# A change to a kernel

A Trainium2 kernel in Tile for eight cores. Each change is traced through the code before it is run; then its result is given, and at the end why.

## The inputs

From the reference program:

~~~python
kernel_name = 'mk_seq_postln_d2_jaxref_r8_6c1e16'
~~~

The reference program's inputs, by name, type and shape, before any split over the cores:

~~~text
L0_attn_x: bfloat16 [4, 512, 512]
L0_attn_A_log: bfloat16 [512, 16]
L0_attn_D: bfloat16 [512]
L0_attn_x_proj_w: bfloat16 [48, 512]
L0_attn_dt_proj_w: bfloat16 [512, 16]
L0_attn_dt_proj_b: bfloat16 [512]
L0_ffn_router_w: bfloat16 [512, 16]
L0_ffn_router_b: bfloat16 [16]
L0_ffn_router_bias: bfloat16 [16]
L0_ffn_ew1: bfloat16 [16, 512, 128]
L0_ffn_eb1: bfloat16 [16, 128]
L0_ffn_ew2: bfloat16 [16, 512, 128]
L0_ffn_eb2: bfloat16 [16, 128]
L0_ffn_ew3: bfloat16 [16, 128, 512]
L0_ffn_eb3: bfloat16 [16, 512]
L0_ffn_sw1: bfloat16 [512, 256]
L0_ffn_sb1: bfloat16 [256]
L0_ffn_sw2: bfloat16 [512, 256]
L0_ffn_sb2: bfloat16 [256]
L0_ffn_sw3: bfloat16 [256, 512]
L0_ffn_sb3: bfloat16 [512]
L1_attn_w_q: bfloat16 [512, 512]
L1_attn_w_k: bfloat16 [512, 512]
L1_attn_w_v: bfloat16 [512, 512]
L1_attn_w_o: bfloat16 [512, 512]
L1_ffn_w1: bfloat16 [1792, 512]
L1_ffn_w1_scale: bfloat16 [14, 4]
L1_ffn_w3: bfloat16 [1792, 512]
L1_ffn_w3_scale: bfloat16 [14, 4]
L1_ffn_w2: bfloat16 [512, 1792]
L1_ffn_w2_scale: bfloat16 [4, 14]
~~~

## The kernel

This version passes the check below. Parts that the changes do not touch are left out, as marked.

~~~python
import ml_dtypes
import numpy as np
import concourse.bass as bass
from concourse import mybir
from concourse.libnrt import PhysicalAddress, get_dma_mask_from_physical, logical_to_physical_core_id
F = mybir.dt.float32
B = mybir.dt.bfloat16
H = mybir.dt.float16
AL = mybir.AluOpType
AF = mybir.ActivationFunctionType
AX = mybir.AxisListType
PSUM = bass.MemoryType.PSUM
ET = mybir.EngineType
AB = ("core_a", "core_b")
ALLC = ("core_a", "core_b", "hbm")
GROUPS = [list(range(8))]
KG = ((0,), (1, 2), (3, 4), (5, 6, 7))
def input_shard_spec():
    return {
        "L0_attn_x": (AB, None, None),
        "L0_attn_A_log": ("hbm", None),
        "L0_attn_D": ("hbm",),
# ... lines 23 to 35 left out
def _peer(arm, f):
    r = arm.logical % 8
    ph = logical_to_physical_core_id(arm.logical - r + f(r), arm.node_id_4)
    pa = PhysicalAddress.from_phys(ph, node_id=arm.node_id_4)
    return r, pa, get_dma_mask_from_physical(int(arm) % 128, ph)
def kernel(tc, ins, outs):
# ... lines 42 to 53 left out
    with ExitStack() as ctx:
        P = ctx.enter_context(tc.tile_pool(name="persist", bufs=1))
        def sb(shape, dt=B, name=None, pool=P, **kw):
            return pool.tile(shape, dt, name=name, **kw)
# ... lines 58 to 60 left out
        idHt = sb([128, 128], H, "idH")
        nc.gpsimd.tensor_copy(idHt[:], ident)
        idH = idHt[:]
        tie = cst[:, 128:144]
# ... lines 65 to 71 left out
        S1cm = tc.tile_pool(name="s1", bufs=1)
        S1 = S1cm.__enter__()
        xt = sb([128, 4, 512], B, "xt", S1)
        for t in range(4):
            (nc.scalar if t % 2 else nc.sync).dma_start(out=xt[:, t, :], in_=ins["L0_attn_x"][0, t * 128 : (t + 1) * 128, :])
        wx = sb([48, 512], B, "wx", S1)
        nc.sync.dma_start(out=wx[:], in_=ins["L0_attn_x_proj_w"][:, :])
# ... lines 79 to 119 left out
        for q in range(4):
            s = slice(q * 4, q * 4 + 4)
            nc.sync.dma_start(out=ew1[:, s], in_=ins["L0_ffn_ew1"][s].rearrange("e (p k) i -> p e k i", k=4))
            nc.sync.dma_start(out=ew2[:, s], in_=ins["L0_ffn_ew2"][s].rearrange("e (p k) i -> p e k i", k=4))
        for a in range(2):
            cs = slice(a * 128, a * 128 + 128)
            nc.sync.dma_start(out=ew1[:, 16 + a], in_=ins["L0_ffn_sw1"][:, cs].rearrange("(p k) i -> p k i", k=4))
            nc.sync.dma_start(out=ew2[:, 16 + a], in_=ins["L0_ffn_sw2"][:, cs].rearrange("(p k) i -> p k i", k=4))
        ones_row = sb([1, 128], B, "ones_row")
        nc.vector.memset(ones_row[:], 1.0)
        nhalf = sb([128, 2], F, "nhalf")
        nc.gpsimd.memset(nhalf[:], -0.5)
        payA = sb([128, 1024], B, "payA")
        payF = sb([128, 2688], B, "payF")
# ... lines 134 to 136 left out
        KR = sb([128, 8, 258], H, "KR")
        VR = sb([128, 2, 32, 17], H, "VR")
        gat = [sb([128, 8, 512], B, "gat%d" % i) for i in range(2)]
        for g, eng in zip(gat, (nc.vector, nc.gpsimd)):
            eng.memset(g[:].rearrange("p r d -> p (r d)").bitcast(F), 0.0)
        cc = ctx.enter_context(
            tc.collective(replica_groups=GROUPS, shared_outs=[agA[:], agF[:], rbuf[:], VR[:], gat[0][:], gat[1][:], KR[:]], sems=10)
        )
        vb = sb([128, 4, 256], H, "vb")
        x1n = sb([128, 2, 512], H, "x1n")
        def ln_stats(pieces, name, eps=1e-5):
            st = sb([128, 2, 2, 6], F, name + "_st")
            mv = sb([128, 2, 2], F, name + "_mv")
            rs = sb([128, 2], F, name + "_rs")
            for i in range(len(pieces[0])):
                for tb, pcs in enumerate(pieces):
                    nc.vector.bn_stats(out=st[:, tb, i, :], in_=pcs[i])
            for tb, pcs in enumerate(pieces):
                nc.vector.bn_aggr(out=mv[:, tb, :], in_=st[:, tb, 0 : len(pcs), :].rearrange("p a b -> p (a b)"))
            nc.vector.tensor_scalar(out=rs[:], in0=mv[:, :, 1], scalar1=eps, scalar2=None, op0=AL.add)
            nc.gpsimd.tensor_tensor(out=rs[:], in0=rs[:], in1=nhalf[:], op=AL.pow)
            return mv, rs
        def layernorm1(v, dst, name):
            st = sb([128, 6], F, name + "_st")
            mv = sb([128, 2], F, name + "_mv")
            rs = sb([128, 1], F, name + "_rs")
            nc.vector.bn_stats(out=st[:], in_=v)
            nc.vector.bn_aggr(out=mv[:], in_=st[:])
            nc.vector.tensor_scalar(out=rs[:], in0=mv[:, 1:2], scalar1=1e-5, scalar2=None, op0=AL.add)
            nc.gpsimd.tensor_tensor(out=rs[:], in0=rs[:], in1=nhalf[:, 0:1], op=AL.pow)
            nc.vector.tensor_scalar(out=dst, in0=v, scalar1=mv[:, 0:1], scalar2=rs[:], op0=AL.subtract, op1=AL.mult)
        def layernorm(vs, dst, name, between=None):
            st = sb([128, 2, 6], F, name + "_st")
            mv = sb([128, 2, 2], F, name + "_mv")
            rs = sb([128, 2], F, name + "_rs")
            nb = sb([128, 2], F, name + "_nb")
            for tb, v in enumerate(vs):
                nc.vector.bn_stats(out=st[:, tb, :], in_=v)
                nc.vector.bn_aggr(out=mv[:, tb, :], in_=st[:, tb, :])
            nc.vector.tensor_scalar(out=rs[:], in0=mv[:, :, 1], scalar1=1e-5, scalar2=None, op0=AL.add)
            nc.gpsimd.tensor_tensor(out=rs[:], in0=rs[:], in1=nhalf[:], op=AL.pow)
            nc.vector.tensor_scalar(out=nb[:, 0:1], in0=mv[:, 1, 0:1], scalar1=-1.0, scalar2=None, op0=AL.mult)
            if between:
                between()
            nc.vector.tensor_scalar(out=dst[:, 0, :], in0=vs[0], scalar1=mv[:, 0, 0:1], scalar2=rs[:, 0:1], op0=AL.subtract, op1=AL.mult)
            nc.scalar.activation(out=nb[:, 1:2], in_=nb[:, 0:1], func=AF.Identity, scale=rs[:, 1:2])
            nc.scalar.activation(out=dst[:, 1, :], in_=vs[1], func=AF.Identity, scale=rs[:, 1:2], bias=nb[:, 1:2])
        with tc.tile_pool(name="ps1", bufs=1, space=PSUM) as PP:
            def tp_tile():
                return PP.tile([128, 1024], B, name="tp", tag="tp", bufs=2)
            xT = sb([128, 4, 512], B, "xT", S1)
            for t in range(4):
                tp = tp_tile()
                for k in range(4):
                    nc.tensor.transpose(tp[:, k * 128 : (k + 1) * 128], xt[:, t, k * 128 : (k + 1) * 128], ident)
                (nc.vector.tensor_copy if t % 2 == 0 else nc.scalar.copy)(
                    out=xT[:, :, t * 128 : (t + 1) * 128], in_=tp[:, 0:512].rearrange("p (k t) -> p k t", k=4)
                )
# ... lines 195 to 204 left out
            xps = PP.tile([128, 2, 512], F, name="xps", tag="bc", bufs=2)
            for t in range(4):
                for k in range(4):
                    nc.tensor.matmul(
                        xps[0:48, 0, t * 128 : (t + 1) * 128], wxT[:, k, :], xT[:, k, t * 128 : (t + 1) * 128],
                        start=(t == 0 and k == 0), stop=(t == 3 and k == 3), skip_group_check=True,
                    )
            xhi = sb([48, 512], H, "xhi", S1)
            xlo = sb([16, 512], H, "xlo", S1)
            nc.scalar.copy(out=xhi[:], in_=xps[0:48, 0, :])
            nc.vector.tensor_tensor(out=xlo[0:16, :], in0=xps[0:16, 0, :], in1=xhi[0:16, :], op=AL.subtract)
            dtps = PP.tile([128, 2, 512], F, name="dtps", tag="bc", bufs=2)
            for b in range(2):
# ... lines 218 to 230 left out
            diagD = sb([128, 2, 128], H, "diagD", S1)
            nc.gpsimd.tensor_scalar(out=dtbf[:, 1, :], in0=dtbf[:, 1, :], scalar1=1.0, scalar2=1.0 / 64, op0=AL.add, op1=AL.mult)
            for b in range(2):
                nc.gpsimd.tensor_scalar(out=diagD[:, b, :], in0=ident, scalar1=dtbf[:, 1, b : b + 1], scalar2=None, op0=AL.mult)
            selB = sb([48, 48], H, "selB", S1)
            nc.gpsimd.tensor_scalar(out=selB[:], in0=ident[0:48, 0:48], scalar1=1.0 / 64, scalar2=None, op0=AL.mult)
            accs = [PP.tile([128, 2, 256], F, name="acc%d" % i, tag="acc%d" % i) for i in range(2)]
            for t in range(4):
                for b in range(2):
                    nc.tensor.matmul(
                        accs[t // 2][:, t % 2, b * 128 : (b + 1) * 128], xo[:, b, t * 128 : (t + 1) * 128], diagD[:, b, :],
                        start=(t % 2 == 0 and b == 0), stop=False, skip_group_check=True,
                    )
            dAs = []
            for i in range(3):
                d = sb([128, 2, 512], F, "dA%d" % i, S1)
                nc.gpsimd.memset(d[:, :, 0:1], 0.0)
                dAs.append(d)
            hs, cs, POOLHC = {}, {}, (2, 6, 10)
            def outer(n):
                hc = S1.tile([128, 2, 512], H, name="hc", tag="hc", bufs=3)
                for lo, hi in ((0, 4),) if n < 15 else ((0, 2), (2, 4)):
                    ts = slice(lo * 128, hi * 128)
                    (nc.gpsimd if n in POOLHC else nc.vector).tensor_tensor(
                        out=hc[:, :, ts], in0=hs[n][:, :, ts], in1=cs[n][:, 1:2, ts].to_broadcast([128, 2, hi * 128 - lo * 128]), op=AL.mult
                    )
                    for t in range(lo, hi):
                        for b in range(2):
                            nc.tensor.matmul(
                                accs[t // 2][:, t % 2, b * 128 : (b + 1) * 128], hc[:, b, t * 128 : (t + 1) * 128], idH,
                                start=False, stop=(n == 15 and t % 2 == 1 and b == 1), skip_group_check=True,
                            )
            sch = ctx.enter_context(ExitStack())
# ... lines 264 to 266 left out
            for n in range(16):
# ... lines 268 to 270 left out
                bc = PP.tile([128, 2, 512], F, name="bc", tag="bc", bufs=2)
                for w in range(2):
                    r = 16 + 16 * w + n
                    nc.tensor.matmul(bc[:, w, :], (idH[0:48] if w else selB)[:, r : r + 1].to_broadcast([48, 128]), xhi[:], start=True, stop=True)
                bcs = S1.tile([128, 2, 512], H, name="bcs", tag="bcs", bufs=5)
                cs[n] = bcs
                (nc.scalar.copy if n else nc.vector.tensor_copy)(out=bcs[:], in_=bc[:])
                if n == 0:
                    for b in range(2):
                        nc.vector.tensor_tensor(out=u[:, b, :], in0=dt[:, b, :], in1=xo[:, b, :], op=AL.mult)
                dBx = S1.tile([128, 2, 512], H, name="dBx", tag="dBx", bufs=4)
                (nc.gpsimd if n else nc.vector).tensor_tensor(out=dBx[:], in0=u[:], in1=bcs[:, 0:1, :].to_broadcast([128, 2, 512]), op=AL.mult)
                h = S1.tile([128, 2, 512], H, name="h", tag="h", bufs=4)
                hs[n] = h
# ... lines 285 to 287 left out
                )
                if n - 1 not in POOLHC and n:
                    outer(n - 1)
                if n - 3 in POOLHC:
# ... lines 292 to 301 left out
                if n in (5, 6, 7):
                    w = n - 5
                    tp = tp_tile()
                    for i in range(7):
                        src = w2n[:, i * 128 : (i + 1) * 128] if w == 2 else (w1n, w3n)[w][:, i, :]
                        nc.tensor.transpose(tp[:, i * 128 : (i + 1) * 128], src, ident)
                    nc.scalar.copy(out=payF[:, w * 896 : (w + 1) * 896], in_=tp[:, 0:896])
# ... lines 309 to 317 left out
            for hf in range(2):
                (nc.scalar.copy if hf else nc.vector.tensor_copy)(out=vb[:, hf * 2 : hf * 2 + 2, :], in_=accs[hf][:])
            for arm in tc.SwitchCoreId([ET.Pool]):
                r, pa, mask = _peer(arm, lambda r: r ^ 1)
# ... lines 322 to 326 left out
            for tb in range(2):
                for src, off in ((own[tb], hb_v * 256), (rbuf[:, tb, :], (1 - hb_v) * 256)):
                    nc.vector.tensor_scalar(
                        out=x1n[:, tb, bass.ds(off, 256)], in0=src, scalar1=mv[:, tb, 0:1], scalar2=rs[:, tb : tb + 1],
                        op0=AL.subtract, op1=AL.mult,
                    )
            for i in range(9):
                fill = PP.tile([128, 512], F, name="fill", tag="tp", bufs=2)
                nc.tensor.matmul(fill[:], idH, vb[:, 0:2, :].rearrange("p a c -> p (a c)"), start=True, stop=True)
            sch.close()
        S1cm.__exit__(None, None, None)
        def transpose_x(PPool, xn, dst, strided, tag="tpx"):
            for tb in range(2):
                tp = PPool.tile([128, 4, 128], H, name="tpx", tag=tag, bufs=2)
                for k in range(4):
                    src = xn[:, tb, :].rearrange("t (p k) -> t p k", k=4)[:, :, k] if strided else xn[:, tb, k * 128 : (k + 1) * 128]
                    nc.tensor.transpose(tp[:, k, :], src, idH)
                (nc.vector.tensor_copy if tb else nc.scalar.copy)(out=dst[:, :, tb * 128 : (tb + 1) * 128], in_=tp[:])
        Q0 = ctx.enter_context(tc.tile_pool(name="q0", bufs=1))
        x2n = sb([128, 2, 512], H, "x2n", Q0)
        x2T = sb([128, 2, 4, 128], H, "x2T", Q0)
        x3n = sb([128, 2, 512], H, "x3n", Q0)
        x3T = sb([128, 4, 256], H, "x3T", Q0)
        qkp = sb([128, 8, 1024], B, "qkp", Q0)
        with tc.tile_pool(name="m", bufs=1) as M, tc.tile_pool(name="psm", bufs=1, space=PSUM) as PP:
            ew3 = sb([128, 18, 512], B, "ew3", M)
            nc.vector.tensor_copy(ew3[:, 0:17:4, 0:1], rbuf[:, 0, 0:5].unsqueeze(2))
            nc.sync.dma_start(out=ew3[:, 16:18], in_=ins["L0_ffn_sw3"][:, :].rearrange("(a p) o -> p a o", p=128))
            for q in range(4):
                nc.sync.dma_start(out=ew3[:, q * 4 : q * 4 + 4], in_=ins["L0_ffn_ew3"][q * 4 : q * 4 + 4].rearrange("e p o -> p e o"))
            x1T = sb([128, 4, 256], H, "x1T", M)
            nc.gpsimd.memset(qkp[:].rearrange("p g f -> p (g f)").bitcast(F), 0.0)
            for g in range(8):
                nc.gpsimd.tensor_copy(
                    out=qkp[:, g, :].bitcast(F).rearrange("p (a c) -> p a c", c=16)[:, :, 0:8],
                    in_=agA[:, g, 0:512].bitcast(F).rearrange("p (a c) -> p a c", c=8),
                )
            nc.gpsimd.tensor_tensor(
                out=payF[:].rearrange("p (w i c) -> p (w i) c", w=3, c=128), in0=payF[:].rearrange("p (w i c) -> p (w i) c", w=3, c=128),
                in1=wsc[:].rearrange("p w i -> p (w i)").unsqueeze(2).to_broadcast([128, 21, 128]), op=AL.mult,
            )
            inc = cc.remote_dma_broadcast_einops(agF[:], payF[:], remote_sem=cc.sems[2], repeat="R p f -> S p R f")
            cc.wait_inc(cc.sems[2], inc, acquire=[agF[:]])
            sch2.close()
            gT = sb([17, 256], H, "gT", M)
            nc.vector.memset(gT[:], 1.0)
            gm = sb([128, 2, 8], F, "gm", M)
            nc.vector.memset(gm[:], -1e30)
            WORK = [ET.PE, ET.Activation, ET.DVE]
            def load_ids(lo, hi, top):
                _, v = nc.values_load_multi_w_load_instructions(ids[0:1, lo:hi], engines=WORK, min_val=0, max_val=top, skip_runtime_bounds_check_because="sorted expert numbers and their count lie in range by construction")
                return v
            def expert_mm(e):
                static = isinstance(e, int)
                hps = PP.tile([128, 2, 256], F, name="hps", tag="hps", bufs=2)
                for w, W in enumerate((ew1, ew2)):
                    for k in range(4):
                        lhs = W[:, e, k, :] if static else W[:, bass.ds(e, 1), k, :].rearrange("p a i -> p (a i)")
                        nc.tensor.matmul(hps[:, w, :], lhs, x1T[:, k, :], start=(w == 0 and k == 0), stop=(w == 1 and k == 3), skip_group_check=True)
                return hps
            def expert_up(e, hps):
                static = isinstance(e, int)
                if static:
                    b1, b2 = bcol[:, 32 + e - 16 : 33 + e - 16], bcol[:, 34 + e - 16 : 35 + e - 16]
                    w3 = ew3[:, e, :]
                else:
                    b1, b2 = bcol[:, bass.ds(e, 1)], bcol[:, bass.ds(e + 16, 1)]
                    w3 = ew3[:, bass.ds(e, 1), :].rearrange("p a o -> p (a o)")
                s = M.tile([128, 256], F, name="s", tag="s", bufs=3)
                nc.scalar.activation(out=s[:], in_=hps[:, 0, :], func=AF.Silu, bias=b1)
                hg = M.tile([128, 256], B if static else F, name="hg", tag="hg%d" % static, bufs=4)
                nc.vector.scalar_tensor_tensor(out=hg[:], in0=hps[:, 1, :], scalar=b2, in1=s[:], op0=AL.add, op1=AL.mult)
                if not static:
                    gbs = PP.tile([128, 2, 256], F, name="gb", tag="gb", bufs=2)
                    nc.tensor.matmul(gbs[:, 0, :], idH[0:16, bass.ds(e, 1)].to_broadcast([16, 128]), gT[0:16, :], start=True, stop=True)
                    hg2 = M.tile([128, 256], B, name="hg2", tag="hg2", bufs=4)
# ... lines 403 to 405 left out
            def expert_down(hg, w3, last=False, more=False):
                for tb in range(2):
                    nc.tensor.matmul(yps[tb][:], hg[:, tb * 128 : (tb + 1) * 128], w3, start=False, stop=last, skip_group_check=more)
            def expert(e, last=False, more=False):
                expert_down(*expert_up(e, expert_mm(e)), last, more)
            def keep_busy(n):
                for i in range(n):
                    fill = PP.tile([128, 4, 128], H, name="tpx", tag="tpx", bufs=2)
                    nc.tensor.matmul(fill[:].rearrange("p a b -> p (a b)").bitcast(F), idH, x1n[:, 0, 0:256], start=True, stop=True)
            with tc.manual_schedule(engines={ET.DVE, ET.PE}):
                transpose_x(PP, x1n, x1T, True)
                lg = PP.tile([128, 2, 16], F, name="lg", tag="gb", bufs=2)
                for tb in range(2):
                    for k in range(4):
                        nc.tensor.matmul(lg[:, tb, :], x1T[:, k, tb * 128 : (tb + 1) * 128], rw[:, k, :], start=(tb == 0 and k == 0), stop=False, skip_group_check=True)
                    nc.tensor.matmul(lg[:, tb, :], ones_row[:], rb[:], start=False, stop=(tb == 1), skip_group_check=True)
                yps = [PP.tile([128, 512], F, name="y%d" % tb, tag="y%d" % tb) for tb in range(2)]
                for tb in range(2):
                    nc.tensor.matmul(yps[tb][:], idH, x1n[:, tb, :], start=True, stop=False)
                h16, h17 = expert_mm(16), expert_mm(17)
                keep_busy(6)
                mx = sb([128, 2], F, "mx", M)
                nc.vector.reduce_max(out=mx[:], in_=lg[:], axis=AX.X)
                ee = sb([128, 2, 16], F, "ee", M)
                nc.vector.tensor_tensor(out=ee[:], in0=lg[:], in1=mx[:].unsqueeze(2).to_broadcast([128, 2, 16]), op=AL.subtract)
                nc.scalar.activation(out=ee[:], in_=ee[:], func=AF.Exp)
                sm = sb([128, 2], F, "sm", M)
# ... lines 433 to 458 left out
                cps = PP.tile([128, 2, 256], F, name="gb", tag="gb", bufs=2)
# ... lines 460 to 474 left out
                tp = PP.tile([128, 4, 128], H, name="tpx", tag="tpx", bufs=2)
# ... lines 476 to 479 left out
                nc.vector.tensor_scalar(out=ids[:, 16:17], in0=nus[:], scalar1=1.0 / 32, scalar2=None, op0=AL.mult)
                keep_busy(3)
                e6 = load_ids(0, 6, 15)
                h0 = expert_mm(e6[0])
                g16, g17 = expert_up(16, h16), expert_up(17, h17)
                nc.vector.match_replace(out=key[:], in_to_replace=vals[:, 0:8], in_values=key[:], imm_value=-100.0)
                nc.vector.max(out=vals[:, 8:16], in_=key[:])
                nc.vector.tensor_scalar(out=ids[:, 8:16], in0=vals[:, 8:16].bitcast(mybir.dt.int32), scalar1=31, scalar2=None, op0=AL.bitwise_and)
                up = expert_up(e6[0], h0)
                expert_down(*g16)
                expert_down(*g17)
                for tb in range(2):
                    nc.tensor.matmul(yps[tb][:], gT[:, tb * 128 : (tb + 1) * 128], eb3x[:], start=False, stop=False)
                for i, e in enumerate(e6[1:]):
                    hp = expert_mm(e)
                    expert_down(*up)
                    up = expert_up(e, hp)
                keep_busy(5)
                (nused,) = load_ids(16, 17, 16)
                expert_down(*up, True)
            with tc.If(nused > 6):
                for i, e in enumerate(load_ids(6, 10, 15)):
                    expert(e, i == 3, True)
                with tc.If(nused > 10):
                    for i, e in enumerate(load_ids(10, 16, 15)):
                        expert(e, i == 5, True)
            for i in range(7):
                fill = PP.tile([128, 2, 256], F, name="hps", tag="hps", bufs=2)
                nc.tensor.matmul(fill[:].rearrange("p a b -> p (a b)"), ident, ew3[:, i, :], start=True, stop=True)
            layernorm([yps[tb][:] for tb in range(2)], x2n, "ln2")
        agVO = agA[:].rearrange("p (m s2) f -> p m s2 f", s2=2)
        with tc.tile_pool(name="a", bufs=1) as A, tc.tile_pool(name="psa", bufs=1, space=PSUM) as PP:
            KO = sb([128, 8, 258], H, "KO", A)
            VO = sb([128, 2, 32, 17], H, "VO", A)
            nc.gpsimd.memset(KO[:, :, 256:258], 0.0)
            nc.gpsimd.memset(VO[:, :, :, 16:17], 1.0)
            at = sb([128, 2, 512], H, "at", A)
            aT = sb([128, 4, 256], H, "aT", A)
            shf = sb([128, 1], F, "shf", A)
            nc.gpsimd.memset(shf[:], 70.0)
            rcpall = sb([128, 8, 8], F, "rcpall", A)
            warm = sb([128, 1], F, "warm", A)
            Qp, Qa, pos, pts, sq, spare = {}, {}, {}, {}, {}, {}
            def bank(tag="prj"):
                return PP.tile([128, 512], F, name="prj", tag=tag, bufs=2 if tag == "po" else 1)
            def keep_busy(g, n):
                nc.tensor.matmul(spare[g][:, 0:n], selH, qkp[:, 0, 0:n], start=True, stop=True, skip_group_check=True)
            def pair_send(dst, src, sem):
                for arm in tc.SwitchCoreId([ET.Pool]):
                    r, pa, mask = _peer(arm, lambda r: r ^ 1)
                    cc.remote_dma(dst, src, remote_sem=cc.sems[sem], pid=pa.pnc, routing_id=pa.rid, dma_engine_mask=mask)
                cc.wait_inc(cc.sems[sem], bin(mask).count("1"), acquire=[dst])
            def send_k(m):
                lo, hi = KG[m][0], KG[m][-1] + 1
                pair_send(KR[:, lo:hi, :].rearrange("p a c -> p (a c)"), KO[:, lo:hi, :].rearrange("p a c -> p (a c)"), (3, 6, 7, 8)[m])
            def keys(g, kb, pr=slice(0, 128)):
                T, cs = (KO, KR)[kb // 2], slice((kb % 2) * 128, (kb % 2) * 128 + 128)
                return T[pr, g, cs]
            def proj_q(g, ps, act=False):
                for k in range(4):
                    nc.tensor.matmul(ps, qkp[:, g, k * 128 : (k + 1) * 128], x2T[:, :, k, :], start=(k == 0), stop=(k == 3))
                Qp[g] = A.tile([128, 256], H, name="Qp", tag="Qp", bufs=4)
                if act:
                    nc.scalar.mul(out=Qp[g][:], in_=ps, mul=0.25)
                else:
                    nc.vector.tensor_scalar(out=Qp[g][:], in0=ps, scalar1=0.25, scalar2=None, op0=AL.mult)
            def square_q(g, act=False):
                sq[g] = A.tile([128, 256], B, name="sqq", tag="sqq", bufs=3)
                if act:
                    nc.scalar.activation(out=sq[g][:], in_=Qp[g][:], func=AF.Square)
                else:
                    nc.gpsimd.tensor_tensor(out=sq[g][:], in0=Qp[g][:], in1=Qp[g][:], op=AL.mult)
            def proj_k(gs, ps):
                for i, g in enumerate(gs):
                    for k in range(4):
                        nc.tensor.matmul(
                            ps[:, i * 256 : (i + 1) * 256], qkp[:, g, 512 + k * 128 : 640 + k * 128], x2T[:, :, k, :],
                            start=(i == 0 and k == 0), stop=(i == len(gs) - 1 and k == 3), skip_group_check=True,
                        )
            def own(gs):
                return KO[:, gs[0] : gs[0] + len(gs), 0:256]
            def evac_k(gs, ps):
                nc.vector.tensor_scalar(out=own(gs), in0=ps[:, 0 : 256 * len(gs)].rearrange("p (i c) -> p i c", c=256), scalar1=indc[:], scalar2=None, op0=AL.add)
            def square_k(src, n, act=False):
                t = A.tile([128, 512], B, name="sqk", tag="sqk", bufs=3)
                o = t[:, 0 : 256 * n].rearrange("p (i c) -> p i c", c=256)
                if act:
                    nc.scalar.activation(out=o, in_=src, func=AF.Square)
                else:
                    nc.gpsimd.tensor_tensor(out=o, in0=src, in1=src, op=AL.mult)
                return t[:, 0 : 256 * n]
            def norms_k(sqt, dst, ps):
                n = sqt.shape[1]
                nc.tensor.matmul(ps[:, 0:n], selH, sqt, start=True, stop=True)
                nc.vector.tensor_reduce(out=dst, in_=ps[:, 0:n].rearrange("p (i c) -> p i c", c=256), axis=AX.X, op=AL.max)
            def kmax(gs, T=None):
                return (T or KO)[:].bitcast(B)[:, gs[0] : gs[0] + len(gs), 256]
            km0 = sb([128, 2], F, "km0", A)
            def bound(g, nq=None):
                if nq is None:
                    nq = bank("mx")[:, 0:256]
                    nc.tensor.matmul(nq, selH, sq[g][:], start=True, stop=True)
                km = A.tile([128, 1], F, name="km", tag="km", bufs=2)
                pair = (kmax((g,)), kmax((g,), KR)) if g else (km0[:, 0:1], km0[:, 1:2])
                nc.vector.tensor_tensor(out=km[:], in0=pair[0], in1=pair[1], op=AL.max)
                bd = A.tile([128, 256], F, name="bd", tag="bd", bufs=2)
                nc.vector.tensor_scalar(out=bd[:], in0=nq, scalar1=km[:], scalar2=1.02, op0=AL.mult, op1=AL.mult)
                rt = A.tile([128, 256], mybir.dt.int32, name="rt", tag="rt", bufs=2)
                nc.vector.tensor_scalar(out=rt[:], in0=bd[:].bitcast(mybir.dt.int32), scalar1=0.5, scalar2=532676608.0, op0=AL.mult, op1=AL.add)
                q = A.tile([128, 256], H, name="Qa", tag="Qa", bufs=4)
                nc.vector.tensor_tensor(out=q[:], in0=Qp[g][:], in1=rt[:].bitcast(F), op=AL.subtract)
                Qa[2 * g], Qa[2 * g + 1] = q[:, 0:128], q[:, 128:256]
            def soft(u, s, bias=0.0):
                g = u // 2
                sT = PP.tile([128, 2, 4, 128], F, name="sT", tag="sT", bufs=2)
                for kb in range(4):
                    for jj in range(2):
                        j = 2 * s + jj
                        pr = slice(32 * j, 32 * j + 32)
                        nc.tensor.matmul(sT[:, jj, kb, :], keys(g, kb, pr), Qa[u][pr, :], start=(kb == 0), stop=(kb == 3), skip_group_check=True)
                pts[u, s] = A.tile([128, 2, 4, 128], B, name="pt", tag="pt", bufs=3)
                nc.scalar.activation(out=pts[u, s][:], in_=sT[:], func=AF.Exp, bias=bias)
            def pv(u, s):
                g, qb = u // 2, u % 2
                if qb == 0 and s == 0:
                    ps = PP.tile([128, 512], F, name="po", tag="po", bufs=2)
                    pos[g] = ps[:, 0:256].rearrange("p (q j c) -> p q j c", q=2, j=4)
                    spare[g] = ps[:, 256:512]
                for jj in range(2):
                    j = 2 * s + jj
                    for kb in range(4):
                        nc.tensor.matmul(
                            pos[g][:, qb, j, 0:17], pts[u, s][:, jj, kb, :], (VO, VR)[kb // 2][:, kb % 2, g * 4 + j, :],
                            start=(qb == 0 and j == 0 and kb == 0), stop=(qb == 1 and j == 3 and kb == 3), skip_group_check=True,
                        )
            def norm(g):
                po = pos[g]
                rcp = rcpall[:, g, :].rearrange("p (q j) -> p q j", q=2)
                nc.vector.reciprocal(out=rcp, in_=po[:, :, :, 16])
                nc.vector.tensor_tensor(
                    out=at[:, :, g * 64 : (g + 1) * 64].rearrange("p q (j c) -> p q j c", c=16), in0=po[:, :, :, 0:16],
                    in1=rcp.unsqueeze(3).to_broadcast([128, 2, 4, 16]), op=AL.mult,
                )
            def feat(k, tag="mx"):
                tp = PP.tile([128, 2, 128], H, name="tpo", tag=tag, bufs=2 if tag == "po" else 1)
                for tb in range(2):
                    nc.tensor.transpose(tp[:, tb, :], at[:, tb, k * 128 : (k + 1) * 128], idH)
                nc.vector.tensor_copy(out=aT[:, k, :].rearrange("p (t c) -> p t c", t=2), in_=tp[:])
            vps = {}
            def out_part(ks, tb):
                for k in ks:
                    if k == 0:
                        vps[tb] = bank("mx" if tb else "prj")
                        nc.tensor.matmul(vps[tb][:], idH, x2n[:, tb, :], start=True, stop=False)
                    o = 768 + (k % 2) * 128
                    nc.tensor.matmul(vps[tb][:], aT[:, k, tb * 128 : (tb + 1) * 128], agVO[:, :, k // 2, o : o + 128], start=False, stop=(k == 3))
# ... lines 636 to 639 left out
            def check_sums():
                rall = rcpall[:].rearrange("p a b -> p (a b)")
                nc.vector.tensor_scalar(out=okm[:], in0=rall, scalar1=1e28, scalar2=None, op0=AL.is_le)
                nc.vector.scalar_tensor_tensor(out=okm[:], in0=rall, scalar=1e-33, in1=okm[:], op0=AL.is_ge, op1=AL.mult)
                nc.vector.tensor_reduce(out=okl[:], in_=okm[:], axis=AX.X, op=AL.min)
                nc.vector.tensor_copy(out=okb[:], in_=okl[:])
            def finish(name, between=None):
                layernorm([vps[tb][:] for tb in range(2)], x3n, name, between)
                for tb in range(2):
                    tp = PP.tile([128, 4, 128], H, name="tpx3", tag="po", bufs=2)
                    for k in range(4):
                        nc.tensor.transpose(tp[:, k, :], x3n[:, tb, k * 128 : (k + 1) * 128], idH)
                    (nc.scalar.copy if tb else nc.vector.tensor_copy)(out=x3T[:, :, tb * 128 : (tb + 1) * 128], in_=tp[:])
            with tc.manual_schedule(engines={ET.PE, ET.Activation, ET.DVE, ET.Pool}):
                for tb in range(2):
                    tp = PP.tile([128, 4, 128], H, name="tpx", tag="po", bufs=2)
                    for k in range(4):
                        nc.tensor.transpose(tp[:, k, :], x2n[:, tb, k * 128 : (k + 1) * 128], idH)
                    (nc.scalar.copy if tb else nc.vector.tensor_copy)(out=x2T[:, tb], in_=tp[:])
                nc.scalar.activation(out=warm[:], in_=shf[:], func=AF.Exp, scale=0.0)
                ps = bank("po")
                proj_k((0,), ps)
# ... lines 662 to 673 left out
                ps = PP.tile([128, 2, 512], F, name="sT", tag="sT", bufs=2)
                sr = square_k(KR[:, 0:1, 0:256], 1, True)
                for k2 in range(2):
                    for d in range(4):
                        o = 512 + (d % 2) * 128
                        nc.tensor.matmul(ps[:, k2, :], x2T[:, k2, d, :], agVO[:, :, d // 2, o : o + 128], start=(d == 0), stop=(d == 3))
                        if k2 and d == 1:
                            norms_k(sr, km0[:, 1:2], bank("po"))
                nc.scalar.copy(out=VO[:, :, :, 0:16], in_=ps[:].rearrange("p k (h c) -> p k h c", c=16))
                pair_send(VR[:].rearrange("p a h c -> p (a h c)"), VO[:].rearrange("p a h c -> p (a h c)"), 9)
                bound(0, nq0[:, 0:256])
                nk = PP.tile([128, 2, 512], F, name="sT", tag="sT", bufs=2)
                norms_k(s12, kmax((1, 2)), nk[:, 0, :])
                send_k(1)
                proj_q(1, bank("mx")[:, 0:256])
                square_q(1)
                ps = bank("po")
                proj_k((3, 4), ps)
                evac_k((3, 4), ps)
                sk = square_k(own((3, 4)), 2)
                for k in range(34):
                    g, r = k // 4, k % 4
                    if k < 32:
                        soft(k // 2, k % 2, shf[:])
                    if k > 1:
                        pv((k - 2) // 2, k % 2)
                        if k == 31:
                            out_part((0, 1, 2), 0)
                        elif k not in (2, 6) and (r or g > 5) and k < 32:
                            for i in range(2):
                                keep_busy((k - 2) // 4, 256)
                    if r == 0 and g + 2 < 8:
                        proj_q(g + 2, bank()[:, 0:256])
                        square_q(g + 2)
                    if r == 1 and g:
                        norm(g - 1)
                    if k == 2 or (r == 1 and 0 < g < 7):
                        bound(g + 1)
                    if k == 2:
                        ps = bank()
                        proj_k((5, 6), ps)
                        evac_k((5, 6), ps)
                    if k == 6:
                        ps = bank()
                        proj_k((7,), ps)
                        evac_k((7,), ps)
                        s7 = square_k(own((7,)), 1)
                    if k == 3:
                        norms_k(sk, kmax((3, 4)), bank("mx"))
                        send_k(2)
                        sk = square_k(own((5, 6)), 2)
                    if k == 7:
# ... lines 726 to 737 left out
                fills = [PP.tile([128, 2, 512], F, name="sT", tag="sT", bufs=2) for i in range(2)]
# ... lines 739 to 743 left out
            with tc.If(safe < 128):
                with tc.For_i(0, 8, hint_engines=()) as g:
# ... lines 746 to 748 left out
                    qp = A.tile([128, 256], H, name="Qp", tag="Qp", bufs=4)
                    nc.vector.tensor_scalar(out=qp[:], in0=ps[:, 0:256], scalar1=0.25, scalar2=None, op0=AL.mult)
                    kt = A.tile([128, 2, 256], H, name="kt", tag="kt", bufs=1)
                    for i, T in enumerate((KO, KR)):
                        nc.vector.tensor_copy(kt[:, i, :], T[:, bass.ds(g, 1), 0:256].rearrange("p a c -> p (a c)"))
                    mps = bank()
                    for qb in range(2):
                        nm = A.tile([128, 128], H, name="negm", tag="negm", bufs=2)
                        nc.vector.memset(nm[:], 0.0)
                        for j in range(4):
                            sp = bank("mx")
                            pr = slice(32 * j, 32 * j + 32)
                            nc.tensor.matmul(sp[:], qp[pr, qb * 128 : (qb + 1) * 128], kt[pr].rearrange("p a c -> p (a c)"), start=True, stop=True)
                            nc.vector.tensor_reduce(out=nm[:, 32 * j + 16 : 32 * j + 17], in_=sp[:], axis=AX.X, op=AL.max, negate=True)
                        nc.tensor.matmul(mps[:, qb * 128 : (qb + 1) * 128], nm[:], idH, start=(qb == 0), stop=(qb == 1), skip_group_check=True)
                    qa = A.tile([128, 256], H, name="Qa", tag="Qa", bufs=4)
                    nc.vector.tensor_tensor(out=qa[:], in0=mps[:, 0:256], in1=qp[:], op=AL.add)
                    po = PP.tile([128, 512], F, name="po", tag="po", bufs=2)[:, 0:256].rearrange("p (q j c) -> p q j c", q=2, j=4)
                    for qb in range(2):
                        for s in range(2):
                            sT = PP.tile([128, 2, 4, 128], F, name="sT", tag="sT", bufs=2)
                            for kb in range(4):
                                for jj in range(2):
                                    j = 2 * s + jj
                                    pr = slice(32 * j, 32 * j + 32)
                                    nc.tensor.matmul(sT[:, jj, kb, :], kt[pr, kb // 2, (kb % 2) * 128 : (kb % 2) * 128 + 128], qa[pr, qb * 128 : (qb + 1) * 128], start=(kb == 0), stop=(kb == 3), skip_group_check=True)
                            pt = A.tile([128, 2, 4, 128], B, name="pt", tag="pt", bufs=3)
                            nc.scalar.activation(out=pt[:], in_=sT[:], func=AF.Exp)
                            for jj in range(2):
                                j = 2 * s + jj
                                for kb in range(4):
                                    nc.tensor.matmul(
                                        po[:, qb, j, 0:17], pt[:, jj, kb, :], (VO, VR)[kb // 2][:, kb % 2, bass.ds(g * 4 + j, 1), :].rearrange("p a c -> p (a c)"),
                                        start=(qb == 0 and j == 0 and kb == 0), stop=(qb == 1 and j == 3 and kb == 3), skip_group_check=True,
                                    )
                    rcp = A.tile([128, 2, 4], F, name="rcpf", tag="rcpf", bufs=1)
# ... lines 785 to 794 left out
        with tc.tile_pool(name="f", bufs=1) as Fp, tc.tile_pool(name="psf", bufs=1, space=PSUM) as PP:
            hT = sb([128, 14, 256], B, "hT", Fp)
            yps = [PP.tile([128, 512], F, name="fy%d" % tb, tag="y%d" % tb) for tb in range(2)]
            ag2 = agF[:].rearrange("p (m s2) f -> p m s2 f", s2=2)
            for n in range(14):
                hps = PP.tile([128, 2, 256], F, name="hps", tag="hps", bufs=4)
                for w in range(2):
                    for k in range(4):
                        o = w * 896 + (n % 7) * 128
                        nc.tensor.matmul(hps[:, w, :], agF[:, 2 * k + n // 7, o : o + 128], x3T[:, k, :], start=(w == 0 and k == 0), stop=(w == 1 and k == 3), skip_group_check=True)
                s = Fp.tile([128, 256], F, name="s", tag="s", bufs=3)
                nc.scalar.activation(out=s[:], in_=hps[:, 0, :], func=AF.Silu)
# ... lines 807 to 813 left out
            for tb in range(2):
                layernorm1(yps[tb][:], o4[:, tb, :], "ln4%d" % tb)
                for arm in tc.SwitchCoreId([ET.Pool]):
# ... lines 817 to 820 left out
                    if r:
                        pa = PhysicalAddress.from_phys(phys[0], node_id=arm.node_id_4)
                        cc.remote_dma(gat[tb][:, r, :], o4[:, tb, :], remote_sem=cc.sems[4 + tb], pid=pa.pnc, routing_id=pa.rid, dma_engine_mask=masks[r])
                    else:
                        nc.gpsimd.tensor_copy(gat[tb][:, 0, :], o4[:, tb, :])
                        cc.wait_inc(cc.sems[4 + tb], sum(bin(m).count("1") for m in masks[1:]), acquire=[gat[tb][:, 1:8, :]])
                for q in range(4):
# ... lines 828 to 832 left out
~~~

## The check

Each version is built for the chip and then run in the instruction-level simulator with its race detector on. The run must end, and the outputs must be finite and agree with the reference within bounds. A version can fail by a data race, a semaphore race, a deadlock, NaN or inf, wrong values, a read of memory that it has not written, or a refusal by the build. The simulator fills memory that was never written with NaN and refuses most reads of bytes that still belong to an earlier tile. Tile gives a tile its slot at its first write; tiles of one tag take their slots in the order in which the code first writes them, while other ready work may be reordered; a deadlock over slots is found when the kernel is built.

## Change 1, to the kernel above

~~~diff
--- before.py
+++ after.py
@@ -348,6 +348,10 @@
         x3n = sb([128, 2, 512], H, "x3n", Q0)
         x3T = sb([128, 4, 256], H, "x3T", Q0)
         qkp = sb([128, 8, 1024], B, "qkp", Q0)
+        KO = sb([128, 8, 258], H, "KO", Q0)
+        VO = sb([128, 2, 32, 17], H, "VO", Q0)
+        QM = [sb([128, 2, 4, 128], H, "QM%d" % i, Q0) for i in range(3)]
+        shf = sb([128, 1], F, "shf", Q0)
         with tc.tile_pool(name="m", bufs=1) as M, tc.tile_pool(name="psm", bufs=1, space=PSUM) as PP:
             ew3 = sb([128, 18, 512], B, "ew3", M)
             nc.vector.tensor_copy(ew3[:, 0:17:4, 0:1], rbuf[:, 0, 0:5].unsqueeze(2))
@@ -367,6 +371,11 @@
             )
             inc = cc.remote_dma_broadcast_einops(agF[:], payF[:], remote_sem=cc.sems[2], repeat="R p f -> S p R f")
             cc.wait_inc(cc.sems[2], inc, acquire=[agF[:]])
+            nc.gpsimd.memset(KO[:, :, 256:258], 0.0)
+            nc.gpsimd.memset(VO[:, :, :, 16:17], 1.0)
+            nc.gpsimd.memset(shf[:], 70.0)
+            for t in QM:
+                nc.gpsimd.memset(t[:].rearrange("p a j c -> p (a j c)").bitcast(F), 0.0)
             sch2.close()
             gT = sb([17, 256], H, "gT", M)
             nc.vector.memset(gT[:], 1.0)
@@ -503,20 +512,14 @@
                 with tc.If(nused > 10):
                     for i, e in enumerate(load_ids(10, 16, 15)):
                         expert(e, i == 5, True)
-            for i in range(7):
+            for i in range(10):
                 fill = PP.tile([128, 2, 256], F, name="hps", tag="hps", bufs=2)
                 nc.tensor.matmul(fill[:].rearrange("p a b -> p (a b)"), ident, ew3[:, i, :], start=True, stop=True)
             layernorm([yps[tb][:] for tb in range(2)], x2n, "ln2")
         agVO = agA[:].rearrange("p (m s2) f -> p m s2 f", s2=2)
         with tc.tile_pool(name="a", bufs=1) as A, tc.tile_pool(name="psa", bufs=1, space=PSUM) as PP:
-            KO = sb([128, 8, 258], H, "KO", A)
-            VO = sb([128, 2, 32, 17], H, "VO", A)
-            nc.gpsimd.memset(KO[:, :, 256:258], 0.0)
-            nc.gpsimd.memset(VO[:, :, :, 16:17], 1.0)
             at = sb([128, 2, 512], H, "at", A)
             aT = sb([128, 4, 256], H, "aT", A)
-            shf = sb([128, 1], F, "shf", A)
-            nc.gpsimd.memset(shf[:], 70.0)
             rcpall = sb([128, 8, 8], F, "rcpall", A)
             warm = sb([128, 1], F, "warm", A)
             Qp, Qa, pos, pts, sq, spare = {}, {}, {}, {}, {}, {}
@@ -586,18 +589,27 @@
                 nc.vector.tensor_scalar(out=bd[:], in0=nq, scalar1=km[:], scalar2=1.02, op0=AL.mult, op1=AL.mult)
                 rt = A.tile([128, 256], mybir.dt.int32, name="rt", tag="rt", bufs=2)
                 nc.vector.tensor_scalar(out=rt[:], in0=bd[:].bitcast(mybir.dt.int32), scalar1=0.5, scalar2=532676608.0, op0=AL.mult, op1=AL.add)
-                q = A.tile([128, 256], H, name="Qa", tag="Qa", bufs=4)
-                nc.vector.tensor_tensor(out=q[:], in0=Qp[g][:], in1=rt[:].bitcast(F), op=AL.subtract)
-                Qa[2 * g], Qa[2 * g + 1] = q[:, 0:128], q[:, 128:256]
+                m = QM[g % 3]
+                if g:
+                    q = A.tile([128, 256], H, name="Qa", tag="Qa", bufs=2)
+                    nc.vector.tensor_tensor(out=q[:], in0=Qp[g][:], in1=rt[:].bitcast(F), op=AL.subtract)
+                    for j in range(4):
+                        pr = slice(32 * j, 32 * j + 32)
+                        nc.vector.tensor_copy(out=m[pr, :, j, :], in_=q[pr].rearrange("p (q c) -> p q c", q=2))
+                else:
+                    for q in range(2):
+                        for j in range(4):
+                            pr, cs = slice(32 * j, 32 * j + 32), slice(q * 128, q * 128 + 128)
+                            nc.vector.tensor_tensor(out=m[pr, q, j, :], in0=Qp[g][pr, cs], in1=rt[pr, cs].bitcast(F), op=AL.subtract)
             def soft(u, s, bias=0.0):
                 g = u // 2
-                sT = PP.tile([128, 2, 4, 128], F, name="sT", tag="sT", bufs=2)
+                sT = PP.tile([128, 4, 2, 128], F, name="sT", tag="sT", bufs=2)
                 for kb in range(4):
-                    for jj in range(2):
-                        j = 2 * s + jj
-                        pr = slice(32 * j, 32 * j + 32)
-                        nc.tensor.matmul(sT[:, jj, kb, :], keys(g, kb, pr), Qa[u][pr, :], start=(kb == 0), stop=(kb == 3), skip_group_check=True)
-                pts[u, s] = A.tile([128, 2, 4, 128], B, name="pt", tag="pt", bufs=3)
+                    nc.tensor.matmul(
+                        sT[:, kb, :, :], keys(g, kb), QM[g % 3][:, u % 2, 2 * s : 2 * s + 2, :],
+                        start=(kb % 2 == 0), stop=(kb % 2 == 1), skip_group_check=True,
+                    )
+                pts[u, s] = A.tile([128, 4, 2, 128], B, name="pt", tag="pt", bufs=3)
                 nc.scalar.activation(out=pts[u, s][:], in_=sT[:], func=AF.Exp, bias=bias)
             def pv(u, s):
                 g, qb = u // 2, u % 2
@@ -609,7 +621,7 @@
                     j = 2 * s + jj
                     for kb in range(4):
                         nc.tensor.matmul(
-                            pos[g][:, qb, j, 0:17], pts[u, s][:, jj, kb, :], (VO, VR)[kb // 2][:, kb % 2, g * 4 + j, :],
+                            pos[g][:, qb, j, 0:17], pts[u, s][:, kb, jj, :], (VO, VR)[kb // 2][:, kb % 2, g * 4 + j, :],
                             start=(qb == 0 and j == 0 and kb == 0), stop=(qb == 1 and j == 3 and kb == 3), skip_group_check=True,
                         )
             def norm(g):
@@ -699,9 +711,6 @@
                         pv((k - 2) // 2, k % 2)
                         if k == 31:
                             out_part((0, 1, 2), 0)
-                        elif k not in (2, 6) and (r or g > 5) and k < 32:
-                            for i in range(2):
-                                keep_busy((k - 2) // 4, 256)
                     if r == 0 and g + 2 < 8:
                         proj_q(g + 2, bank()[:, 0:256])
                         square_q(g + 2)
~~~

### Trace

1. The diff in order.
 - KO, VO and shf move from pool A to Q0, and three new tiles `QM` of [128, 2, 4, 128] fp16 join them.
 - Their GpSimd memsets now follow `cc.wait_inc(cc.sems[2], ...)` and precede `sch2.close()`.
 - The fill loop after the expert blocks goes from 7 to 10 trips (tag hps, `ew3[:, i, :]`).
 - The old declarations and memsets in A go.
 - `bound` writes `QM[g % 3]`, and its tag Qa drops to bufs=2.
 - `soft` uses sT and pt of [128, 4, 2, 128], with four full-height matmuls instead of eight 32-row ones.
 - `pv` swaps its pt indices to `[:, kb, jj, :]`.
 - The `keep_busy` calls in the k loop go.

2. Does the move overflow SBUF? Per partition, KO is 8·258·2 = 4128 bytes, VO 2176, QM 3·2048 = 6144, and shf a few bytes. Q0 becomes about 10,240·2 + 4096 + 12,480, or 37,000 bytes. The printed M tiles are ew3 18,432, x1T 2048, s 3072, hg0 4096, hg1 2048, hg2 2048 and small ones, about 32,500. The large visible long-lived tiles are ew1 and ew2 36,864, payA 2048, payF 5376, KR and VR 6304, gat 16,384, vb and x1n 4096. agA and agF, read as eight blocks of 1024 and 2688 bf16, add 59,392. That is about 130,500, and about 200,000 with Q0 and M. The Trainium skill's SBUF page gives about 208 KiB usable, or 212,992 bytes. Some small persist tiles are in left-out lines, so the total is not exact, but the margin exceeds 5 KiB.

3. Are the moved tiles initialised under the same names before use? `nc.gpsimd.memset(KO[:, :, 256:258], 0.0)`, VO's column 16 at 1.0, and shf at 70.0 are the old lines. KO columns 0:256 still come from `evac_k`, and VO 0:16 from the ACT copy. `warm` and `soft(..., shf[:])` read shf later. Each QM tile is 1024 fp16, viewed as 512 fp32 zeros, so all its bytes are written. Q0 stays open through pool A. These are SBUF operands, which GpSimd may write.

4. Can the new Pool position hang? The memsets stand behind a wait for the agF broadcast. That wait is fed by sends which each core issues just above it; none depends on KO, VO, QM or shf. The waits for K and V come later on the same queue. No cycle appears.

5. The ten fills: i = 0..9 reads `ew3[:, 0]` to `ew3[:, 9]`, inside 18 and loaded by the q loop. The output is 512 fp32, one bank, and hps keeps bufs=2. Nothing reads it.

6. `bound(0)`: for q=0, j=0 the DVE subtracts `rt[0:32, 0:128]` from `Qp[0][0:32, 0:128]` into `m[0:32, 0, 0, :]`. For q=1, j=3 it uses partitions 96:128, columns 128:256, into `m[96:128, 1, 3, :]`. Shapes are [32, 128] throughout. Could the two SBUF inputs start in different quadrants, which the skill's VectorE page says can hang? Both use the same `pr`, so they never do. The bitcast int32 to fp32 keeps the width.

7. `bound(g)` for g ≥ 1 subtracts into q, then copies `q[pr]` as [32, 2, 128] into `m[pr, :, j, :]`, also [32, 2, 128]. Input and output start at the same partition. The off-diagonal blocks are never written after the memset, so they remain zero through every reuse.

8. Reuse of three QM buffers: bound(1) runs at k=2, bound(2) at k=5, bound(3) at k=9, bound(7) at k=25. bound(3) rewrites QM[0], whose last readers are `soft` at k=3. bound(7) rewrites QM[1], last read by group 4 at k=19. Group 7 is first read at k=28. Every write follows its earlier readers in program order, so the dependency tracking gives the write-after-read wait, and the writer never waits on a later instruction.

9. Does the full-height matmul give the same scores? lhsT is `keys(g, kb)`, with `pr` at its default of 0:128: [128, 128]. rhs is [128, 2, 128], and for head j only partitions 32j..32j+31 are nonzero. The sum thus equals the old 32-row product plus zeros times other heads' keys. Could those keys be unwritten or infinite, giving NaN? `proj_k` yields 128 output rows, `evac_k` writes all of them, and `send_k` sends all partitions into KR; qkp's padding is zeroed. They are finite numbers. Group 0's evacuation is in left-out lines; the printed `square_k` over all 128 partitions of KR's group 0 already consumes its full height.

10. PSUM accumulation: `sT[:, kb]` is 256 fp32 = 1024 bytes, so kb 0 and 1 fill the first bank, kb 2 and 3 the second. start at kb=0 clears the first bank's bits, and kb=1 without start finds its columns clear and overwrites, as the skill's PSUM page describes. kb=2 and kb=3 do likewise in the second. No output crosses a bank. The old concurrent row tiles are gone, so no row-tile bank conflict arises here.

11. `pv` consistency: Exp preserves [kb, jj, query], and `pts[u, s][:, kb, jj, :]` picks key block kb for head 2s+jj. At k=2 this is u=0, s=0; at k=33, u=15, s=1. V indexing is unchanged.

12. What hung on the removed `keep_busy`? It wrote `spare[g]` in the po bank with start=True, and no printed line reads spare. The pos chain starts once at qb=0, j=0, kb=0, clearing the bank; every later column set overwrites first, then accumulates over kb. Without the extra clears that still holds, and no wait goes with them.

13. Tag Qa is asked for with bufs=2 in `bound` and bufs=4 in the fallback loop, with equal tile size. Does that starve a slot? In `bound`, q dies after four copies, and the fallback holds one qa per trip, so either count suffices. Whether the builder objects to unequal counts is not shown. The fallback's own sT and pt retain the old index order on both sides and equal byte sizes.

14. Weighing: no printed line yields an unordered access, missing write or wrong index. The riskiest new access is the 128-row read of QM and keys across heads; the zero memset of all three QM tiles, and writes confined to diagonal blocks, close it. The residual doubt is the unequal Qa count. The forecast is that the version passes.

Verdict before the run: it passes the check (chance of passing: 85 in 100).

### Result

The version was refused by the build.

~~~text
AssertionError: In a pool, same tags must have the same bufs, align_bytes and offset, but bufs 4 != 2 or align_bytes 32 != 32 or offset None != None for Qa
~~~

## Trying a fix

Step 13 found the unequal counts. In the message, 4 is the fallback loop's `qa` and 2 is the count the change gave `q` in `bound`; both use tag Qa in pool A. The fallback needs one tile per trip, so it takes 2, keeping the change's count.

~~~diff
--- before.py
+++ after.py
@@ -771,5 +771,5 @@
                             nc.vector.tensor_reduce(out=nm[:, 32 * j + 16 : 32 * j + 17], in_=sp[:], axis=AX.X, op=AL.max, negate=True)
                         nc.tensor.matmul(mps[:, qb * 128 : (qb + 1) * 128], nm[:], idH, start=(qb == 0), stop=(qb == 1), skip_group_check=True)
-                    qa = A.tile([128, 256], H, name="Qa", tag="Qa", bufs=4)
+                    qa = A.tile([128, 256], H, name="Qa", tag="Qa", bufs=2)
                     nc.vector.tensor_tensor(out=qa[:], in0=mps[:, 0:256], in1=qp[:], op=AL.add)
                     po = PP.tile([128, 512], F, name="po", tag="po", bufs=2)[:, 0:256].rearrange("p (q j c) -> p q j c", q=2, j=4)
~~~

Both printed Qa requests now ask for 2, and the other printed tags of pool A agree. Each `q` dies after its four copies and each `qa` within its trip, so two slots cannot starve. Pool A asks for no more bytes. The remaining doubt is a fault that the refusal hid, such as the SBUF total while M is open or a use of Qa in left-out lines. Chance of passing: 87 in 100.

The patched version passed the check.

The pass confirms that equal counts for Qa let the build finish and that the bytes hold; the patched version was not run on a chip. The patch cures the fault and adds no order within a trip, since each trip of the fallback loop asks for one `qa`. It gives up the fallback's count of 4 and keeps all of the change. Restoring 4 in `bound` was the other place to mend, at the price of the change's smaller count.

## Why change 1 failed

The rule that decides the case comes from the build's message: within one pool, all tiles of one tag must be asked for with the same `bufs`, `align_bytes` and `offset`. Before the change the requests in `bound` and in the block under `with tc.If(safe < 128):` asked for equal counts, and neither sets `align_bytes` or `offset`, so these lines kept the rule. That the fallback block may not be taken at run time does not matter, because the build traces it all the same.

On a chip. The build refuses this version, so no program exists and nothing reaches a chip.

The trace in hindsight. Step 13 went wrong. It set `bufs=2` in `bound` beside `bufs=4` in the fallback loop, then asked only whether two slots would starve a tile, and left the builder's view as "not shown". Step 14 carried this as residual doubt and still forecast a pass. Liveness was the wrong test: slots belong to the tag, so two counts for one tag describe one resource in two ways.

The printed helpers pointed there. `bank` uses `bufs=2 if tag == "po" else 1` and `feat` repeats the same expression, so each tag keeps one count; Qp and pt also keep 4 and 3 in the main path and the fallback.

Step 4 rests on a false premise, though its conclusion holds. By default `cc.wait_inc` executes nothing and holds no engine: it declares that the semaphore will gain a count, and this core's later reads and writes of the buffers in `acquire=` wait for it. The new memsets do not touch `agF`, so they do not stand behind that wait, and the waits for K and V do not sit on the Pool queue either. The indexing, zero-block and PSUM steps agree with the patched version, which passed.

To carry over. When a change sets or alters `bufs`, `align_bytes` or `offset` on a tile whose tag is requested elsewhere in the same pool, compare every other request of that tag, fallback branches included; the builder refuses unequal values, and unequal counts even where the smaller would be enough.
